# A change to a kernel

A Trainium2 kernel in Tile. Each change is traced through the code before it is run; then its result is given, and at the end why.

## The kernel

This version passes the check below. Parts that the changes do not touch are left out, as marked.

~~~python
import math
from contextlib import ExitStack, nullcontext
import concourse.bass as bass
import concourse.tile as tile
from concourse import mybir
from concourse.masks import make_identity
from concourse._compat import with_exitstack
F32 = mybir.dt.float32
F32R = mybir.dt.float32r
I32 = mybir.dt.int32
AF = mybir.ActivationFunctionType
ALU = mybir.AluOpType
AX = mybir.AxisListType
PSUM = bass.MemoryType.PSUM
P = 128
D = 512
KT = D // P
NB = 8
HB = 4
TOK = HB * P
NG = 8
NREP = 4
HD = 128
SQ = 32
NQ = P // SQ
IC = 1792
NI = IC // P
LN_EPS = 1e-5
RMS_EPS = 1e-5
def f32(ap):
    return ap.bitcast(F32)
@with_exitstack
def tile_layers(ctx: ExitStack, tc: tile.TileContext, t, out: bass.AP):
    nc = tc.nc
    def pool(stack, name, bufs, space=None, side="left"):
        kw = {"side": side}
        if space is not None:
            kw["space"] = space
        return stack.enter_context(tc.tile_pool(name=name, bufs=bufs, reuse_waits="tile", **kw))
    const = pool(ctx, "const", 1)
    stage = pool(ctx, "stage", 3)
    small = pool(ctx, "small", 3)
    big = pool(ctx, "big", 2)
    dram = ctx.enter_context(tc.tile_pool(name="dram", bufs=1, space=bass.MemoryType.DRAM))
# ... lines 45 to 48 left out
    def split_pool(h, lo, src):
        nc.gpsimd.tensor_scalar(h, src, 1.0, 1.0, ALU.mult, ALU.mult)
        nc.gpsimd.tensor_tensor(lo, src, f32(h), ALU.subtract)
    def split_fast(h, lo, src):
        nc.scalar.copy(h, src)
        nc.vector.tensor_tensor(lo, src, f32(h), ALU.subtract)
    def split_both(h, lo, src):
        nc.scalar.copy(h, src)
        nc.gpsimd.tensor_tensor(lo, src, f32(h), ALU.subtract)
    def load_split(dram_ap, h, lo, split, n=D):
        s = stage.tile([P, D], F32, name="wstage")
        nc.sync.dma_start(s[:, :n], dram_ap)
        split(h, lo, s[:, :n])
    def mm3(o, ah, al, bh, bl, start, stop):
        nc.tensor.matmul(o, ah, bl, start=start, stop=False)
        nc.tensor.matmul(o, ah, bh, start=False, stop=False)
        nc.tensor.matmul(o, al, bh, start=False, stop=stop)
    def layernorm_stats(x, keep=None):
        st = small.tile([P, 6], F32, name="bnst")
        nc.vector.bn_stats(st, x)
        mv, rstd = keep or (small.tile([P, 2], F32, name="mv"), small.tile([P, 1], F32, name="rstd"))
        nc.vector.bn_aggr(mv, st)
        nc.gpsimd.tensor_scalar(rstd, mv[:, 1:2], 1.0, LN_EPS, ALU.mult, ALU.add)
        nc.gpsimd.tensor_tensor(rstd, rstd, nhalf[:, 0:1], ALU.pow)
        return mv, rstd
    def layernorm_x(x, stats=None):
        mv, rstd = stats or layernorm_stats(x)
        xn = stage.tile([P, D], F32, name="xn", bufs=2)
        nc.vector.tensor_scalar(xn, x, mv[:, 0:1], rstd, ALU.subtract, ALU.mult)
        return xn
    def layernorm_t(xn, nh, nl, cols, ps_tr, extra=None):
        tp = ps_tr.tile([P, KT, P], F32, name="tr")
        for k in range(KT):
            nc.tensor.transpose(tp[:, k, :], xn[:, k * P : (k + 1) * P], ident)
        if nh is not None:
            layernorm_cut(tp, nh, nl, cols, extra)
        return tp
    def layernorm_cut(tp, nh, nl, cols, extra=None):
        nc.scalar.copy(nh[:, :, cols], tp)
        nc.vector.tensor_tensor(nl[:, :, cols], tp, f32(nh[:, :, cols]), ALU.subtract)
        if extra is not None:
            nc.scalar.copy(extra[:, :, cols], tp)
    def layernorm_T(hf, ps_tr, extra=None, keep=None):
        nh = big.tile([P, KT, TOK], F32R, name="xnT_h")
        nl = big.tile([P, KT, TOK], F32R, name="xnT_l")
        for b in range(HB):
            st = keep and layernorm_stats(xs[hf][:, b, :], keep(b))
            layernorm_t(layernorm_x(xs[hf][:, b, :], st), nh, nl, slice(b * P, (b + 1) * P), ps_tr, extra)
        return nh, nl
    xs = [const.tile([P, HB, D], F32, name=f"xs{hf}") for hf in range(2)]
# ... lines 99 to 101 left out
    kvp = pool(skv, "kvp", 2, side="right")
    s0 = ctx.enter_context(ExitStack())
    w0 = pool(s0, "w0", 1)
    l0 = pool(s0, "l0", 1)
    cTh = [cpool.tile([P, KT, TOK], F32R, name=f"cT_h{hf}") for hf in range(2)]
    cTl = [cpool.tile([P, KT, TOK], F32R, name=f"cT_l{hf}") for hf in range(2)]
    ps_kv = pool(skv, "ps_kv", 3, PSUM, "right")
    sln = skv.enter_context(ExitStack())
    ps_tr = pool(sln, "ps_tr", 2, PSUM, "right")
    ps_s = pool(s0, "ps_s", 1, PSUM)
    ps_mm = pool(s0, "ps_mm", 2, PSUM)
    wts = {}
    def tile_w0(nm):
        wts[nm] = tuple(
            w0.tile([P, KT, D], F32R, name=("wkf0_" if nm == "WkT" else "wq0_") + p) for p in "hl"
        )
    tile_w0("WqT")
    tile_w0("WkT")
    mvk = w0.tile([P, NB, 2], F32, name="mvk")
    rsk = w0.tile([P, NB], F32, name="rsk")
    vcol = w0.tile([P, KT], F32, name="vcol")
    ucol = w0.tile([P, KT], F32, name="ucol")
    usum = w0.tile([P, 1], F32, name="usum")
    trow = w0.tile([P, NB], F32, name="trow")
    def load_w0(nm, split):
        h, lo = wts[nm]
        for k in range(KT):
# ... lines 129 to 137 stand in the diff
            ps = ps_mm.tile([P, TOK], F32, name="mm")
            cols = slice(j * P, (j + 1) * P)
            for k in range(KT):
                mm3(
                    ps, w[0][:, k, cols], w[1][:, k, cols], src[0][:, k, :], src[1][:, k, :],
# ... lines 143 to 180 stand in the diff
        nc.gpsimd.tensor_tensor(trow[:, bs], trow[:, bs], rsk[:, bs], ALU.mult)
        sp = ps_s.tile([P, HB, P], F32, name="s")
        for b in range(HB):
            cols = slice(b * P, (b + 1) * P)
            for j in range(KT):
                nc.tensor.matmul(
                    sp[:, b, :], qT[:, j, cols], kT[:, j, cols], start=(j == 0), stop=(j == KT - 1)
                )
        nm = small.tile([P, HB], F32, name="nm")
        nc.vector.tensor_reduce(nm, sp, AX.X, ALU.max, negate=True)
        nms = l0.tile([P, HB], F32, name="nms")
        nc.vector.tensor_tensor(nms, nm, trow[:, bs], ALU.subtract)
        nc.vector.tensor_tensor(nms, nms, trow[:, bs], ALU.add)
        nc.vector.tensor_scalar(nms, nms, scale0, None, ALU.mult)
        pr = l0.tile([P, HB, P], F32, name="p0")
        sm = small.tile([P, HB], F32, name="sm")
        for b in range(HB):
            nc.scalar.activation(
                pr[:, b, :], sp[:, b, :], AF.Exp, bias=nms[:, b : b + 1], scale=scale0,
                accum_out=sm[:, b : b + 1],
# ... lines 201 to 203 left out
        yield
        tp = ps_tr.tile([P, HB, P], F32, name="tr")
        for b in range(HB):
            nc.tensor.transpose(tp[:, b, :], pr[:, b, :], ident)
        pTh = l0.tile([P, HB, P], F32R, name="p0T")
        pTl = l0.tile([P, HB, P], F32, name="p0").bitcast(F32R)
        nc.scalar.copy(pTh, tp)
        nc.vector.tensor_tensor(pTl, tp, f32(pTh), ALU.subtract)
        for b in range(HB):
            ch, cl = (l0.tile([P, D], F32R, name=f"cn_{p}", bufs=1) for p in "hl")
            load_split(t["ctx"][hf * HB + b], ch, cl, split_pool)
            ps = ps_mm.tile([P, D], F32, name="mm")
            mm3(ps, pTh[:, b, :], pTl[:, b, :], ch, cl, True, True)
            nc.vector.scalar_tensor_tensor(
                xt[:, b, :], ps, rs[:, b : b + 1], xt[:, b, :], ALU.mult, ALU.add
            )
        yield
        xf = l0.tile([P, KT, TOK], F32, name="qx", bufs=2)
        nh, nl = layernorm_T(hf, ps_tr, xf)
        for b in range(HB):
            nc.gpsimd.tensor_tensor(xt[:, b, :], xt[:, b, :], b0, ALU.add)
        yield
        agp = ps_s.tile([P, HB, P], F32, name="s")
        for b in range(HB):
# ... lines 228 to 234 stand in the diff
            gs, agp[:, :, 64:68], gb.unsqueeze(1).to_broadcast([P, HB, 4]), ALU.add
        )
        gm = l0.tile([P, HB], F32, name="gm")
        nc.vector.tensor_reduce(gm, gs, AX.X, ALU.max)
        ge = l0.tile([P, HB, 4], F32, name="ge")
        nc.vector.tensor_tensor(ge, gs, gm.unsqueeze(2).to_broadcast([P, HB, 4]), ALU.subtract)
        nc.scalar.activation(ge, ge, AF.Exp)
        gsum = l0.tile([P, HB], F32, name="gsum")
        nc.vector.tensor_reduce(gsum, ge, AX.X, ALU.add)
        nc.vector.reciprocal(gsum, gsum)
        nc.vector.tensor_tensor(ge, ge, gsum.unsqueeze(2).to_broadcast([P, HB, 4]), ALU.mult)
        top = l0.tile([P, HB], F32, name="top")
        nc.vector.tensor_reduce(top, ge, AX.X, ALU.max)
        rtop = l0.tile([P, HB], F32, name="rtop")
        nc.vector.reciprocal(rtop, top)
        fac = l0.tile([P, HB, 4], F32, name="fac")
        nc.vector.tensor_tensor(fac[:, :, 0], top, rtop, ALU.mult)
        hi = l0.tile([P, HB, 4], F32, name="ghi")
        lo_ = l0.tile([P, HB, 4], F32, name="glo")
# ... lines 254 to 260 left out
        nc.vector.tensor_tensor(
            fac[:, :, 1:4], fac[:, :, 1:4], fac[:, :, 0:1].to_broadcast([P, HB, 3]), ALU.mult
        )
        hm = l0.tile([P, HB, P], F32, name="p0")
        for j, (a, z) in enumerate(((0, 8), (8, 16), (16, 32), (32, 64))):
            nc.vector.tensor_tensor(
                hm[:, :, 64 + a : 64 + z], agp[:, :, a:z], fac[:, :, j : j + 1].to_broadcast([P, HB, z - a]),
                ALU.mult,
            )
        nc.scalar.copy(hm[:, :, 0:64].bitcast(F32R), hm[:, :, 64:128])
        nc.vector.tensor_tensor(
            hm[:, :, 64:128].bitcast(F32R), hm[:, :, 64:128], hm[:, :, 0:64], ALU.subtract
        )
        yield
        tp = ps_tr.tile([P, HB, P], F32, name="tr")
        for b in range(HB):
            nc.tensor.transpose(tp[:, b, :], hm[:, b, :], ident)
        hmT = l0.tile([P, HB, P], F32R, name="p0T")
        nc.scalar.copy(hmT, tp)
        wh, wl = wts["WT"]
        for b in range(HB):
            cols = slice(b * P, (b + 1) * P)
            ps = ps_mm.tile([P, D], F32, name="mm")
            for k in range(KT):
                mm3(ps, nh[:, k, cols], nl[:, k, cols], wh[:, k, :], wl[:, k, :], k == 0, False)
# ... lines 286 to 345 stand in the diff
        r = small.tile([P, 4], F32, name="rr" + kind)
        nc.gpsimd.tensor_tensor(r[:, :n], ms[:, :n], nhalf[:, :n], ALU.pow)
# ... lines 348 to 356 stand in the diff
            kT_d[g, hf] = dram.tile([P, NQ, HB * SQ], F32, name=f"kT_d{g}_{hf}")
            v_d[g, hf] = dram.tile([2, P, HB * HD], F32, name=f"v_d{g}_{hf}")
    kvw, kvo = {}, {}
    def kv_load(g):
        wst = kvw[g] = kvp.tile([P, KT, 2 * HD], F32, name="wkv", bufs=1)
        nc.sync.dma_start(wst, t["kvT"][g].rearrange("(k p) n -> p k n", p=P))
    def kv_cut(g):
        wst = kvw[g]
# ... lines 365 to 371 stand in the diff
                kvp.tile([P, HB, HD], F32, name="kn", bufs=1),
                kvp.tile([P, HB, HD], F32R, name="vh"),
# ... lines 374 to 398 stand in the diff
        nc.sync.dma_start(v_d[g, hf][0], f32(vh).rearrange("p b d -> p (b d)"))
        nc.sync.dma_start(v_d[g, hf][1], f32(vl).rearrange("p b d -> p (b d)"))
        kb = kvp.tile([P, NQ, HB, SQ], F32, name="kT", bufs=1)
        nc.vector.transpose(
            kb.rearrange("p j b a -> p b j a"), kn.rearrange("p b (j c) -> p b j c", c=SQ)
        )
        nc.sync.dma_start(kT_d[g, hf], kb.rearrange("p j b a -> p j (b a)"))
    def kv_group(g):
        kv_load(g)
        kv_cut(g)
        for hf in range(2):
# ... lines 410 to 416 stand in the diff
    su_sb = const.tile([P, NI, KT], F32, name="su_sb")
    sd_sb = const.tile([P, KT, NI], F32, name="sd_sb")
    l1s = ctx.enter_context(ExitStack())
    pst = pool(l1s, "pst", 5)
    pk = pool(l1s, "pk", 2)
    wk = pool(l1s, "wk", 2)
    pwq = pool(l1s, "pwq", 7)
    pv = pool(l1s, "pv", 2)
    ppr = pool(l1s, "ppr", 2)
    mask_sb = wk.tile([P, NQ, P], F32, name="mask_sb", bufs=1)
    MS = ("gate", "up", "down")
    zc = wk.tile([P, len(MS), NI, D // SQ], F32, name="zc", bufs=1)
    ps_q = pool(l1s, "ps_q", 2, PSUM)
    blocks = [(g, hf) for g in range(NG - 2) for hf in range(2)]
    blocks += [(NG - 2, 0), (NG - 1, 0), (NG - 1, 1), (NG - 2, 1)]
    wsets, wset = [], []
    for j, (g, hf) in enumerate(blocks):
        if j == 0 or blocks[j - 1][0] != g:
            wsets.append((g, HB * j))
        wset.append(len(wsets) - 1)
    NU = NG * NB
    xn1 = []
    wq, wo, kTt, vht, vlt = ({} for _ in range(5))
    qps, qss, rqs, qbs, pbs, q_d, p_d, qTs, sps, nms, sms, prs, tps, pTs, avs, aTs, pos = ({} for _ in range(17))
    staged, ready = {}, {}
    def load_dma(kind, v, k):
# ... lines 443 to 446 left out
        else:
            src = t["opT"][(g * NREP + k) * HD : (g * NREP + k + 1) * HD, :]
        nc.sync.dma_start(w, src)
    def wo_tiles(v):
        return tuple(pwo.tile([P, D], F32R, name=f"wo{v % 2}_{p}") for p in "hl")
    def load_cut(kind, v, k):
        if (kind, v, k) in ready:
            h, lo = ready[kind, v, k]
        else:
            h, lo = wo_tiles(v) if kind == "o" else (pwq.tile([P, D], F32R, name=f"wq_{p}") for p in "hl")
        src = staged.pop((kind, v, k))
        nc.scalar.copy(h, src)
        (nc.gpsimd if v else nc.vector).tensor_tensor(lo, src, f32(h), ALU.subtract)
        (wq if kind == "q" else wo)[v, k] = (h, lo)
    def k_load(g, hf):
        kTt[g, hf] = pk.tile([P, NQ, HB, SQ], F32, name="kT")
# ... lines 463 to 465 left out
    def v_load(g, hf):
        for i, (d, p) in enumerate(((vht, "h"), (vlt, "l"))):
            d[g, hf] = pv.tile([P, HB, HD], F32R, name=f"v{p}")
# ... lines 469 to 471 left out
    def q_mm(u, ks):
        j, i = divmod(u, HB)
        v, cols = wset[j], slice(i * P, (i + 1) * P)
        nh, nl = xn1[blocks[j][1]]
        if ks[0] == 0:
            qps[u] = ps_q.tile([P, D], F32, name="mm")
        for k in ks:
            mm3(qps[u], nh[:, k, cols], nl[:, k, cols], *wq[v, k], k == 0, k == KT - 1)
    def q_ssq(u):
        ssq = qss[u] = small.tile([P, NREP], F32, name="qssq")
        for r in range(NREP):
            junk = wk.tile([P, HD], F32, name="junkq", bufs=1)
            nc.scalar.activation(
                junk, qps[u][:, r * HD : (r + 1) * HD], AF.Square, accum_out=ssq[:, r : r + 1]
# ... lines 486 to 488 left out
    def q_turn(u):
        q = wk.tile([P, NREP, HD], F32, name="q", bufs=1)
        nc.vector.tensor_tensor(
            q, qps.pop(u).rearrange("p (r d) -> p r d", d=HD),
            rqs.pop(u).unsqueeze(2).to_broadcast([P, NREP, HD]), ALU.mult,
        )
        qb = qbs[u] = wk.tile([P, NQ, NREP, SQ], F32, name="qb", bufs=1)
# ... lines 496 to 498 left out
    def write(src, name):
        d = dram.tile([P, NQ, NREP * SQ], F32, name=name)
# ... lines 501 to 506 left out
    def q_read(u):
        qTs[u] = wk.tile([P, NQ, NREP * SQ], F32, name="qT", bufs=6)
        read(qTs[u], q_d[u])
    def s_mm(u):
        j, i = divmod(u, HB)
        sp = sps[u] = ps_s.tile([P, NQ, P], F32, name="s")
# ... lines 513 to 516 left out
    def s_max(u):
        sp = sps[u]
        nc.vector.tensor_tensor(sp, sp, mask_sb, ALU.add)
        nms[u] = small.tile([P, NQ], F32, name="nm")
        nc.vector.tensor_reduce(nms[u], sp, AX.X, ALU.max, negate=True)
    def s_exp(u):
        pr = prs[u] = ppr.tile([P, NQ, P], F32, name="pr")
        sm = sms[u] = small.tile([P, NQ], F32, name="sm")
        for r in range(NQ):
            nc.scalar.activation(
                pr[:, r, :], sps[u][:, r, :], AF.Exp, bias=nms[u][:, r : r + 1], accum_out=sm[:, r : r + 1]
            )
    def s_norm(u):
# ... lines 530 to 532 left out
        nc.gpsimd.tensor_tensor(pr, pr, rs.unsqueeze(2).to_broadcast([P, NQ, P]), ALU.mult)
    def p_turn(u):
        pb = pbs[u] = wk.tile([P, NQ, NQ, SQ], F32, name="pb", bufs=1)
# ... lines 536 to 543 left out
    def p_cut(u):
        ph, pl = pTs[u] = tuple(pat.tile([P, NREP, P], F32R, name=f"pT_{p}") for p in "hl")
        nc.scalar.copy(ph, tps[u])
        nc.gpsimd.tensor_tensor(pl, tps[u], f32(ph), ALU.subtract)
    def av_mm(u):
        j, i = divmod(u, HB)
        av = avs[u] = ps_o.tile([P, NQ, P], F32, name="o")
        vh, vl = vht[blocks[j]][:, i, :], vlt[blocks[j]][:, i, :]
        ph, pl = pTs[u]
        nc.tensor.matmul(av, vl, ph, start=True, stop=False)
        nc.tensor.matmul(av, vh, ph, start=False, stop=False)
        nc.tensor.matmul(av, vh, pl, start=False, stop=True)
    def av_hi(u):
        aTs[u] = tuple(pat.tile([P, NREP, P], F32R, name=f"aT_{p}") for p in "hl")
# ... lines 558 to 563 left out
    def o_mm(u):
# ... lines 565 to 567 left out
        for r in range(NREP):
            wh, wl = wo[wset[j], r]
# ... lines 570 to 581 left out
        wi = staged[m, c] = wk.tile([P, NREP, P], F32, name="qT", bufs=6).bitcast(I32).rearrange("p r c -> p (r c)")
# ... lines 583 to 602 left out
    def early_unit(m, g, c):
        i = len(fill)
        p, n = {"q": (ps_q, "mm"), "s": (ps_s, "s"), "t": (ps_tr, "tr"), "o": (ps_o, "o")}[BANKS[-1 - i]]
        ps = p.tile([P, D], F32, name=n)
# ... lines 607 to 616 left out
            et[m, c, g] = wk.tile([P, NREP, P], F32, name="qT", bufs=6).rearrange("p r c -> p (r c)")
# ... lines 618 to 626 left out
        if g == KT - 1:
            nextS.append((m, c))
    def early_sum(m, c):
        nc.gpsimd.tensor_tensor(et[m, c, 0], et[m, c, 0], et[m, c, 2], ALU.add)
    def early_tanh(c):
        early[c] = fth.tile([P, TOK], F32, name="the")
        nc.scalar.activation(early[c], et["gate", c, 0], AF.Tanh, scale=0.5)
    def early_gate(c):
        nc.vector.scalar_tensor_tensor(early[c], early[c], 1.0, et["gate", c, 0], ALU.add, ALU.mult)
    def early_up(c):
        nc.vector.scalar_tensor_tensor(early[c], early[c], 0.5, et["up", c, 0], ALU.mult, ALU.mult)
    def first_o(k):
        nc.scalar.copy(wo[0, k][0], staged["o", 0, k])
    def first_rest(k):
        h, lo = wo[0, k]
        (nc.vector if k in (1, 2) else nc.gpsimd).tensor_tensor(lo, staged.pop(("o", 0, k)), f32(h), ALU.subtract)
    tasks = {}
    def at(n, kind, fn, *a):
        tasks.setdefault((n, kind), []).append((fn, a))
    cuts = {("q", 1): (-6, -5, -4, 0), ("q", 8): (45, 48, 51, 52), ("o", 6): (44, 45, 46, 47), ("o", 7): (48, 49, 50, 51)}
    order = []
    for v, (g, u0) in enumerate(wsets[1:], 1):
        for kind, n0 in (("q", u0 - 11), ("o", u0 - 7)):
            order += [(n, kind, v, k) for k, n in enumerate(cuts.get((kind, v), range(n0, n0 + KT)))]
    for n, kind, v, k in sorted(order):
# ... lines 652 to 657 left out
    for j, (g, hf) in enumerate(blocks[1:], 1):
        at(HB * j - 6, "load", k_load, g, hf)
        at(HB * j - 5, "load", v_load, g, hf)
    for i in range(3 * NI):
# ... lines 662 to 688 left out
    def fillers(count):
        for _ in range(count):
            early_unit(*fill.pop(0))
    def norm_stats(b):
        xst[b] = layernorm_stats(xs[b // HB][:, b % HB, :])
    def norm_x(b):
        xnb[b] = layernorm_x(xs[b // HB][:, b % HB, :], xst[b])
    def norm_turn(b):
        hf, i = divmod(b, HB)
        if i == 0:
            xn2[hf] = tuple(big.tile([P, KT, TOK], F32R, name=f"xnT_{p}") for p in "hl")
        xnb[b] = layernorm_t(xnb[b], None, None, None, ps_tr)
    def norm_cut(b):
        hf, i = divmod(b, HB)
        layernorm_cut(xnb[b], *xn2[hf], slice(i * P, (i + 1) * P))
# ... lines 704 to 709 left out
    ROUND = HEAD + [
        (6, q_rms), (1, p_cut),
        (3, s_mm), (7, q_mm, range(KT)), "cut", (3, s_max), (3, s_exp), (6, q_turn), (6, q_write), (3, s_norm),
        (7, q_ssq), "sub", (0, o_mm), (1, av_mm), (3, p_turn), (3, p_write), "kv", "kvout", (0, o_add),
    ]
    ENTRY = [
        (5, q_read), (2, p_read), "load", "int", "store", "kv0", (0, av_cut), (1, p_cut), (6, q_rms),
        (3, s_mm), (7, q_mm, range(KT)), "cut", (3, s_max), (3, s_exp), (6, q_turn), (6, q_write),
        "cut1", (3, s_norm), "cut2", "sub", (0, o_mm), (1, av_mm), (1, av_hi), (7, q_ssq), (3, p_turn), (3, p_write), "kv",
# ... lines 719 to 737 left out
    def round_(n):
        seq = ROUND
        if n in (-2, -1):
            seq = ENTRY
        if n >= NU - 3 * HB:
            seq = LN
        if n >= NU - 7:
            seq = LATE
            at(n, "fill0", fillers, 0 if n == NU - 7 else 3)
            at(n, "fill1", fillers, 4 if n == NU - 7 else 1)
        if n > NU - HB:
            seq = LAST
        for it in seq:
            if callable(it):
                it()
            elif isinstance(it, str):
                for fn, a in tasks.get((n, it), []):
                    fn(*a)
            elif it[1] in (norm_stats, norm_x, norm_turn, norm_cut):
                if n + it[0] in norms:
# ... lines 758 to 766 stand in the diff
        nc.sync.dma_start(zc[i * SQ : (i + 1) * SQ].bitcast(I32).rearrange("p m c b -> p (m c b)"), t["zc"])
    nc.vector.tensor_copy(zc, zc.bitcast(I32))
    xn1.extend(layernorm_T(hf, ps_tr) for hf in range(2))
    sln.close()
    ps_s = pool(l1s, "ps_s1", 2, PSUM)
    for k in range(KT):
        load_cut("q", 0, k)
    for r in range(NREP):
        nc.sync.dma_start(mask_sb[r * SQ : (r + 1) * SQ], t["mask"].rearrange("(i a) c -> a i c", a=SQ))
    for g in range(4, NG - 2):
        kv_group(g)
    k_load(*blocks[0])
    v_load(*blocks[0])
    kv_load(NG - 2)
    kv_cut(NG - 2)
    kv_load(NG - 1)
    with tc.manual_schedule():
        for n, parts in zip(range(-7, -2), ((0, 1, 2), (3,), (4,), (5,), (6,))):
            for i in parts:
                g, hf = NG - 2 + i // 4, i // 2 % 2
                at(n, "kv0" if n < -3 else "kv", kv_part, g, hf, i % 2 * 2)
                if i % 2:
                    at(n, "kv0" if n < -3 else "kvout", kv_out, g, hf)
        at(-7, "kv0", kv_cut, NG - 1)
        at(-2, "kv", kv_part, NG - 1, 1, 2)
        at(-2, "kvout", kv_out, NG - 1, 1)
        def entry_done():
            nonlocal fth, pwo, pat, ps_tr, ps_o
# ... lines 795 to 798 left out
            ps_tr = pool(l1s, "ps_tr1", 2, PSUM)
# ... lines 800 to 822 left out
        for _ in range(2):
# ... lines 824 to 832 left out
    acc = fa.tile([P, KT, 2, TOK], F32, name="acc")
# ... lines 834 to 837 left out
    def unit(eng, wf, g, rhs, s, dst, first, hs=(0, 1)):
        ps = ps_f.tile([P, 2, TOK], F32, name="f")
        w = wf[:, g * P : (g + 1) * P]
        for hf in hs:
            rh, rl = rhs(hf)
            nc.tensor.matmul(ps[:, hf, :], w, rl, start=True, stop=False)
            nc.tensor.matmul(ps[:, hf, :], w, rh, start=False, stop=True)
        sl = slice(hs[0], hs[-1] + 1)
        ps, dst = ps[:, sl, :], dst[:, sl, :]
        if first:
            nc.scalar.activation(dst, ps, AF.Copy, scale=s)
        elif eng == "P":
            nc.vector.scalar_tensor_tensor(ps, ps, s, dst, ALU.mult, ALU.add)
            return ps
        elif eng == "A":
            a2 = fa.tile([P, 2, TOK], F32, name="tmp", bufs=4)[:, sl, :]
            nc.scalar.activation(a2, ps, AF.Copy, scale=s)
            nc.gpsimd.tensor_tensor(dst, dst, a2, ALU.add)
        else:
            nc.vector.scalar_tensor_tensor(dst, ps, s, dst, ALU.mult, ALU.add)
# ... lines 858 to 860 left out
    def up_unit(m, g, c):
        s_sb = sg_sb if m == "gate" else su_sb
# ... lines 863 to 866 left out
        if g == a:
            gu[m, g] = fp.tile([P, 2, TOK], F32, name=f"{m}{g}", bufs=2)
# ... lines 869 to 874 left out
    def merge(m, c):
        a, b = (part(gu[m, g], c) for g in (0, 2))
        late(c).tensor_tensor(a, a, b, ALU.add)
    def silu(c):
        ga = part(gu["gate", 0], c)
        ths[c] = fh.tile([P, 2, TOK], F32, name="th", bufs=3)
        th = part(ths[c], c)
        nc.scalar.activation(th, ga, AF.Silu)
    def gated(c):
        th = hts[c] = ths.pop(c)
        up = upf.pop(c)
        nc.vector.tensor_tensor(part(th, c), part(th, c), part(gu["up", 0], c) if up is None else up, ALU.mult)
    def cast(c):
        th = hts[c]
        hh, hl = (fh.tile([P, 2, TOK], F32R, name=f"h_{p}") for p in "hl")
        if c < NE and c != ORDER[-1]:
            nc.scalar.copy(hh[:, 0, :], early[c])
        nc.scalar.copy(part(hh, c), part(th, c))
        hts[c] = (th, hh, hl)
    def rest(c):
        th, hh, hl = hts[c]
        if c < NE and c != ORDER[-1]:
            late(c).tensor_tensor(hl[:, 0, :], early[c], f32(hh[:, 0, :]), ALU.subtract)
        late(c).tensor_tensor(part(hl, c), part(th, c), part(f32(hh), c), ALU.subtract)
# ... lines 899 to 901 left out
    def down_unit(o, c, hs=None, eng=None):
        if o == 0 and hs != (1,):
            wfs["down", c] = weights("down", c)
        hh, hl = first_h if hs == (0,) else hts[c][1:]
        if eng is None:
            eng = "A" if o in on_act(c) else "V"
        unit(
            eng, wfs["down", c], o, lambda hf: (hh[:, hf, :], hl[:, hf, :]),
            sd_sb[:, o, c : c + 1], acc[:, o], c == ORDER[0], hs or (0, 1),
        )
    first_h = []
    def first_half():
        c = ORDER[-1]
        first_h.extend(fh.tile([P, 1, TOK], F32R, name=f"h1_{p}", bufs=1) for p in "hl")
        nc.scalar.copy(first_h[0][:, 0, :], early[c])
        nc.gpsimd.tensor_tensor(first_h[1][:, 0, :], early[c], f32(first_h[0][:, 0, :]), ALU.subtract)
    ORDER = [c for i in range(NE - 1) for c in (NE + i, i + 1)] + list(range(2 * NE - 1, NI)) + [0]
    DOWN = iter([(o, c) for c in ORDER[:-1] for o in (0, 1, 3, 2)])
    def emit(seq, i):
        c = ORDER[i] if i < NI else NI
        for it in seq.split():
            k, j = it[0], it[1:]
            if k in "gu" and c < NI:
# ... lines 925 to 928 left out
            elif k == "d":
                down_unit(*next(DOWN))
            elif k in "SHCL" and c < NI:
                {"S": silu, "H": gated, "C": cast, "L": rest}[k](c)
    for i in range(NI - 1):
        if i == NI - 6:
            first_half()
        a = f"a{i - NI + 5} " if i >= NI - 5 else ""
# ... lines 937 to 940 left out
        elif i < NI - 2:
# ... lines 942 to 945 left out
    with tc.manual_schedule(engines={ET.PE, ET.DVE, ET.Activation, ET.Pool}):
        c = ORDER[-1]
        def downs(engs):
            for e in engs:
                down_unit(*next(DOWN), eng=e)
# ... lines 951 to 955 left out
        downs("A")
# ... lines 957 to 970 left out
        def turn(hf, b, engs):
            xt = xs[hf]
            tp = ps_f.tile([P, 2, TOK], F32, name="f")
            for i in range(2):
                cols = slice((b + i) * P, (b + i + 1) * P)
                for o in range(KT):
                    nc.tensor.transpose(tp[:, i, o * P : (o + 1) * P], acc[:, o, hf, cols], ident)
            for i, e in enumerate(engs):
                x = xt[:, b + i, :]
                if e == "A":
                    a2 = fa.tile([P, 2, TOK], F32, name="tmp", bufs=4)[:, 0, :]
                    nc.scalar.copy(a2, tp[:, i, :])
                    nc.gpsimd.tensor_tensor(x, a2, x, ALU.add)
                else:
                    nc.vector.tensor_tensor(x, tp[:, i, :], x, ALU.add)
# ... lines 986 to 990 left out
        turn(1, 0, "AV")
        turn(1, 2, "VV")
def kernel(**inputs):
    import numpy as np
    import concourse.bacc as bacc
    from concourse.bass_utils import run_bass_kernel_spmd
    g = {k: np.asarray(v) for k, v in inputs.items()}
    kp = g["L1_xattn_k_proj_w"].T.reshape(D, NG, HD)
    vp = g["L1_xattn_v_proj_w"].T.reshape(D, NG, HD)
    lay = {
        "x": g["x"],
        "ctx": g["ctx_4096"],
        "ctxT": g["ctx_4096"].reshape(NB * P, D).T,
        "mask": g["mask_1x1xSxS2_ff0"].reshape(P, P),
        "WqT": g["L0_xattn_Wq"].T,
        "WkT": g["L0_xattn_Wk"].T,
        "Wq": g["L0_xattn_Wq"],
        "Wk": g["L0_xattn_Wk"],
        "bq": g["L0_xattn_bq"].reshape(1, D),
# ... lines 1010 to 1018 stand in the diff
        "opT": g["L1_xattn_o_proj_w"].T,
# ... lines 1020 to 1030 stand in the diff
    lay["zc"] = np.stack(zs).reshape(3, NI, D // SQ, SQ).transpose(3, 0, 1, 2).reshape(SQ, 3 * NI * D // SQ)
    lay = {k: np.ascontiguousarray(v) for k, v in lay.items()}
    nc = bacc.Bacc("TRN2", target_bir_lowering=False, num_devices=1)
    aps, arrays = {}, {}
    for k, a in lay.items():
        arrays[f"in_{k}"] = a
        aps[k] = nc.dram_tensor(f"in_{k}", a.shape, mybir.dt.from_np(a.dtype), kind="ExternalInput").ap()
    o = nc.dram_tensor("out_0", (NB, P, D), F32, kind="ExternalOutput").ap()
    with tile.TileContext(nc, schedule_with_timeline_sim=True) as tc:
        tile_layers(tc, aps, o)
    r = run_bass_kernel_spmd(nc, [arrays], core_ids=[0])
    return r.results[0]["out_0"]
~~~

## The check

Each version is built for the chip and then run in the instruction-level simulator with its race detector on. The run must end, and the outputs must be finite and agree with the reference within bounds. A version can fail by a data race, a semaphore race, a deadlock, NaN or inf, wrong values, a read of memory that it has not written, or a refusal by the build. The simulator fills memory that was never written with NaN and refuses most reads of bytes that still belong to an earlier tile. Tile gives a tile its slot at its first write; tiles of one tag take their slots in the order in which the code first writes them, while other ready work may be reordered; a deadlock over slots is found when the kernel is built.

## Change 1, to the kernel above

~~~diff
--- before.py
+++ after.py
@@ -129,9 +129,8 @@
             load_split(t[nm][k * P : (k + 1) * P, :], h[:, k, :], lo[:, k, :], split)
     b0 = w0.tile([P, D], F32, name="b0")
     gb = w0.tile([P, 4], F32, name="gb")
-    ag = w0.tile([P, KT, P], F32, name="ag")
+    ag = w0.tile([P, KT, 68], F32, name="ag")
     bTh, bTl = (w0.tile([P, D], F32R, name=f"bT_{p}") for p in "hl")
-    nc.vector.memset(ag[:, :, 68:128], 0.0)
     scale0 = 1.0 / math.sqrt(D)
     def proj_T(w, src, bias, dst):
         for j in range(KT):
@@ -143,38 +142,15 @@
                     k == 0, k == KT - 1,
                 )
             nc.scalar.activation(dst[:, j, :], ps, AF.Identity, bias=bias[:, j : j + 1])
-    def weight_product():
-        wq_, wk_ = wts["WqT"], wts["WkT"]
-        pss = [ps_mm.tile([P, D], F32, name="mm") for _ in range(2)]
-        pss += [ps_kv.tile([P, 2, 2 * HD], F32, name="kv").rearrange("p a b -> p (a b)") for _ in range(2)]
-        for k in range(KT):
-            for j, ps in enumerate(pss):
-                cols = slice(j * P, (j + 1) * P)
-                mm3(
-                    ps, wq_[0][:, k, cols], wq_[1][:, k, cols], wk_[0][:, k, :], wk_[1][:, k, :],
-                    k == 0, k == KT - 1,
-                )
-        mh, ml = (l0.tile([P, KT, D], F32, name="qx", bufs=2).bitcast(F32R) for _ in range(2))
-        for j, ps in enumerate(pss):
-            split_fast(mh[:, j, :], ml[:, j, :], ps)
-        wts["M"] = mh, ml
+    def dot(junk, a, b, o):
+        nc.vector.scalar_tensor_tensor(junk, a, 1.0, b, ALU.mult, ALU.mult, accum_out=o)
     def layer0(hf):
         xt = xs[hf]
-        xn = layernorm_T(
-            hf, ps_tr, keep=lambda b: (mvk[:, hf * HB + b, :], rsk[:, hf * HB + b : hf * HB + b + 1])
-        )
-        if hf == 0:
-            weight_product()
-        yield
-        kT = c_st[hf]
-        qT = w0.tile([P, KT, TOK], F32R, name="wkf0_" + "hl"[hf]).bitcast(F32)
-        proj_T(wts["M"], xn, vcol, qT)
-        yield
+        kT, qT = c_st[hf], qTs0[hf]
         bs = slice(hf * HB, (hf + 1) * HB)
         for b in range(hf * HB, (hf + 1) * HB):
             w = stage.tile([P, D], F32, name="wstage")
-            nc.gpsimd.tensor_tensor(w, xt[:, b - hf * HB, :], u_bc, ALU.mult)
-            nc.scalar.activation(w, w, AF.Identity, accum_out=trow[:, b : b + 1])
+            dot(w, xt[:, b - hf * HB, :], u_bc, trow[:, b : b + 1])
         tm = small.tile([P, HB], F32, name="tm")
         nc.gpsimd.tensor_scalar(tm, mvk[:, bs, 0], usum, None, ALU.mult)
         nc.gpsimd.tensor_tensor(trow[:, bs], trow[:, bs], tm, ALU.subtract)
@@ -228,7 +204,7 @@
             cols = slice(b * P, (b + 1) * P)
             for k in range(KT):
                 nc.tensor.matmul(
-                    agp[:, b, :], xf[:, k, cols], ag[:, k, :], start=(k == 0), stop=(k == KT - 1)
+                    agp[:, b, 0:68], xf[:, k, cols], ag[:, k, :], start=(k == 0), stop=(k == KT - 1)
                 )
         gs = l0.tile([P, HB, 4], F32, name="gs")
         nc.vector.tensor_tensor(
@@ -286,60 +262,6 @@
             nc.tensor.matmul(ps, hmT[:, b, :], bTl, start=False, stop=False)
             nc.tensor.matmul(ps, hmT[:, b, :], bTh, start=False, stop=True)
             nc.vector.tensor_tensor(xt[:, b, :], ps, xt[:, b, :], ALU.add)
-    wk_st, wq_st = (l0.tile([P, KT, D], F32, name="qx", bufs=2) for _ in range(2))
-    for k in range(KT):
-        rows = slice(k * P, (k + 1) * P)
-        nc.sync.dma_start(wq_st[:, k, :], t["Wq"][rows, :])
-        nc.sync.dma_start(wk_st[:, k, :], t["Wk"][rows, :])
-    for b in range(HB):
-        nc.sync.dma_start(xs[0][:, b, :], t["x"][b])
-    bq_bc, bk_bc = (l0.tile([P, D], F32R, name=f"cn_{p}", bufs=1).bitcast(F32) for p in "hl")
-    wkT_st, wqT_st = (l0.tile([P, KT, D], F32, name="k0T", bufs=2) for _ in range(2))
-    for b_bc, b_, w_st, w_ in ((bq_bc, "bq", wkT_st, "WkT"), (bk_bc, "bk", wqT_st, "WqT")):
-        nc.sync.dma_start(b_bc, t[b_].to_broadcast([P, D]))
-        for k in range(KT):
-            nc.sync.dma_start(w_st[:, k, :], t[w_][k * P : (k + 1) * P, :])
-    for k in range(KT):
-        for nm, st_ in (("WqT", wq_st), ("WkT", wk_st)):
-            split_fast(wts[nm][0][:, k, :], wts[nm][1][:, k, :], st_[:, k, :])
-    A, B = layer0(0), layer0(1)
-    next(A)
-    for b_bc, w_st, col in ((bq_bc, wkT_st, vcol), (bk_bc, wqT_st, ucol)):
-        for k in range(KT):
-            nc.vector.scalar_tensor_tensor(w_st[:, k, :], w_st[:, k, :], 1.0, b_bc, ALU.mult, ALU.mult, accum_out=col[:, k : k + 1])
-    u_d = dram.tile([1, D], F32, name="u_d")
-    nc.sync.dma_start(u_d.rearrange("o (k p) -> p (o k)", p=P), ucol)
-    for b in range(HB):
-        nc.sync.dma_start(xs[1][:, b, :], t["x"][HB + b])
-    u_bc = l0.tile([P, HB, P], F32R, name="p0T").bitcast(F32).rearrange("p b c -> p (b c)")
-    nc.sync.dma_start(u_bc, u_d.to_broadcast([P, D]))
-    nc.vector.tensor_reduce(usum, u_bc, AX.X, ALU.add)
-    c_st = [l0.tile([P, KT, TOK], F32, name="k0T", bufs=2) for _ in range(2)]
-    for hf in range(2):
-        for k in range(KT):
-            nc.sync.dma_start(c_st[hf][:, k, :], t["ctxT"][k * P : (k + 1) * P, hf * TOK : (hf + 1) * TOK])
-            (split_both if hf else split_fast)(cTh[hf][:, k, :], cTl[hf][:, k, :], c_st[hf][:, k, :])
-    nc.sync.dma_start(b0, t["ffn_b"].to_broadcast([P, D]))
-    nc.sync.dma_start(gb, t["gate_b"].to_broadcast([P, 4]))
-    nc.sync.dma_start(ag[:, :, 0:64], t["AT"].rearrange("(k p) r -> p k r", p=P))
-    nc.sync.dma_start(ag[:, :, 64:68], t["gwT"].rearrange("(k p) r -> p k r", p=P))
-    bs = stage.tile([P, D], F32, name="wstage")
-    nc.sync.dma_start(bs[0:64, :], t["BT"])
-    nc.sync.dma_start(bs[64:128, :], t["BT"])
-    split_pool(bTh, bTl, bs)
-    next(B)
-    next(A)
-    tile_w0("WT")
-    load_w0("WT", split_pool)
-    next(B)
-    done = False
-    order = [A, B]
-    while order:
-        for it in list(order):
-            try:
-                next(it)
-            except StopIteration:
-                order.remove(it)
     def rms_factor(ssq, n, kind):
         ms = small.tile([P, 4], F32, name="ms" + kind)
         nc.gpsimd.tensor_scalar(ms[:, :n], ssq, 1.0 / HD, RMS_EPS, ALU.mult, ALU.add)
@@ -348,9 +270,6 @@
         return r
     wqn = const.tile([P, HD], F32, name="wqn")
     wkn = const.tile([P, HD], F32, name="wkn")
-    nc.sync.dma_start(wqn, t["qnw"].to_broadcast([P, HD]))
-    nc.sync.dma_start(wkn, t["knw"].to_broadcast([P, HD]))
-    nc.vector.scalar_tensor_tensor(wkn, wkn, 1.0 / math.sqrt(HD), wqn, ALU.mult, ALU.mult)
     kT_d, v_d = {}, {}
     for g in range(NG):
         for hf in range(2):
@@ -365,7 +284,7 @@
         wh, wl = kvw[g] = tuple(kvp.tile([P, KT, 2 * HD], F32R, name=f"wkv_{p}") for p in "hl")
         for k in range(KT):
             split_fast(wh[:, k, :], wl[:, k, :], wst[:, k, :])
-    def kv_part(g, hf, b0_):
+    def kv_part(g, hf, b0_, ps=None):
         wh, wl = kvw[g]
         if b0_ == 0:
             kvo[g, hf] = (
@@ -374,25 +293,30 @@
                 kvp.tile([P, HB, HD], F32R, name="vl"),
             )
         kn, vh, vl = kvo[g, hf]
-        ps = ps_kv.tile([P, 2, 2 * HD], F32, name="kv")
-        for i in range(2):
-            cols = slice((b0_ + i) * P, (b0_ + i + 1) * P)
-            for k in range(KT):
-                mm3(
-                    ps[:, i, :], cTh[hf][:, k, cols], cTl[hf][:, k, cols], wh[:, k, :], wl[:, k, :],
-                    k == 0, k == KT - 1,
-                )
+        if ps is None:
+            ps = ps_kv.tile([P, 2, 2 * HD], F32, name="kv")
+            for i in range(2):
+                cols = slice((b0_ + i) * P, (b0_ + i + 1) * P)
+                for k in range(KT):
+                    mm3(
+                        ps[:, i, :], cTh[hf][:, k, cols], cTl[hf][:, k, cols], wh[:, k, :], wl[:, k, :],
+                        k == 0, k == KT - 1,
+                    )
+            both = [(slice(b0_, b0_ + 2), ps)]
+            ps = [ps[:, i, :] for i in range(2)]
+        else:
+            both = [(slice(b0_ + i, b0_ + i + 1), ps[i].unsqueeze(1)) for i in range(2)]
         ssq = small.tile([P, 2], F32, name="kssq")
         for i in range(2):
             junk = small.tile([P, HD], F32, name="junk", bufs=2)
-            nc.scalar.activation(junk, ps[:, i, 0:HD], AF.Square, accum_out=ssq[:, i : i + 1])
-        bs = slice(b0_, b0_ + 2)
-        nc.scalar.copy(vh[:, bs, :], ps[:, :, HD:])
-        nc.vector.tensor_tensor(vl[:, bs, :], ps[:, :, HD:], f32(vh[:, bs, :]), ALU.subtract)
+            nc.scalar.activation(junk, ps[i][:, 0:HD], AF.Square, accum_out=ssq[:, i : i + 1])
+        for bs, pp in both:
+            nc.scalar.copy(vh[:, bs, :], pp[:, :, HD:])
+            nc.vector.tensor_tensor(vl[:, bs, :], pp[:, :, HD:], f32(vh[:, bs, :]), ALU.subtract)
         rk = rms_factor(ssq, 2, "k")
         for i in range(2):
             nc.vector.scalar_tensor_tensor(
-                kn[:, b0_ + i, :], ps[:, i, 0:HD], rk[:, i : i + 1], wkn, ALU.mult, ALU.mult
+                kn[:, b0_ + i, :], ps[i][:, 0:HD], rk[:, i : i + 1], wkn, ALU.mult, ALU.mult
             )
     def kv_out(g, hf):
         kn, vh, vl = kvo.pop((g, hf))
@@ -410,7 +334,155 @@
             for b0_ in (0, 2):
                 kv_part(g, hf, b0_)
             kv_out(g, hf)
-    for g in range(4):
+    c_st = [l0.tile([P, KT, TOK], F32, name="k0T", bufs=2) for _ in range(2)]
+    wk_st, wq_st = (l0.tile([P, KT, D], F32, name="qx", bufs=2) for _ in range(2))
+    bq_bc, bk_bc = (l0.tile([P, D], F32R, name=f"cn_{p}", bufs=1).bitcast(F32) for p in "hl")
+    wkT_st = big.tile([P, KT, D], F32, name="xnT_h")
+    wqT_st = big.tile([P, KT, D], F32, name="xnT_l")
+    xnT0 = [tuple(big.tile([P, KT, TOK], F32R, name=f"xnT_{p}") for p in "hl") for _ in range(1)]
+    u_d = dram.tile([1, D], F32, name="u_d")
+    qTs0 = [None, None]
+    def load_c(hf, k):
+        nc.sync.dma_start(c_st[hf][:, k, :], t["ctxT"][k * P : (k + 1) * P, hf * TOK : (hf + 1) * TOK])
+    def stats(b):
+        layernorm_stats(xs[b // HB][:, b % HB, :], (mvk[:, b, :], rsk[:, b : b + 1]))
+    xnb0 = {}
+    def normed(b):
+        xnb0[b] = layernorm_x(xs[b // HB][:, b % HB, :], (mvk[:, b, :], rsk[:, b : b + 1]))
+    def turned(b):
+        xnb0[b] = layernorm_t(xnb0[b], None, None, None, ps_tr)
+    def cut0(b):
+        layernorm_cut(xnb0[b], *xnT0[b // HB], slice(b % HB * P, (b % HB + 1) * P))
+    def turns(b):
+        turned(b)
+        cut0(b)
+    def column(w_st, b_bc, col, k):
+        nc.gpsimd.tensor_tensor(w_st[:, k, :], w_st[:, k, :], b_bc, ALU.mult)
+        nc.scalar.activation(w_st[:, k, :], w_st[:, k, :], AF.Identity, accum_out=col[:, k : k + 1])
+    with tc.manual_schedule():
+        w0_st = kvw[0] = kvp.tile([P, KT, 2 * HD], F32, name="wkv", bufs=1)
+        for k in range(KT):
+            nc.sync.dma_start(w0_st[:, k, :], t["kvT"][0][k * P : (k + 1) * P, :])
+            load_c(0, k)
+        for k in range(KT):
+            rows = slice(k * P, (k + 1) * P)
+            nc.sync.dma_start(wq_st[:, k, :], t["Wq"][rows, :])
+            nc.sync.dma_start(wk_st[:, k, :], t["Wk"][rows, :])
+        for b in range(HB):
+            nc.sync.dma_start(xs[0][:, b, :], t["x"][b])
+        nc.sync.dma_start(wqn, t["qnw"].to_broadcast([P, HD]))
+        nc.sync.dma_start(wkn, t["knw"].to_broadcast([P, HD]))
+        nc.sync.dma_start(bq_bc, t["bq"].to_broadcast([P, D]))
+        wh, wl = kvw[0] = tuple(kvp.tile([P, KT, 2 * HD], F32R, name=f"wkv_{p}") for p in "hl")
+        banks = [ps_kv.tile([P, 2, 2 * HD], F32, name="kv")[:, 0, :] for _ in range(3)]
+        banks.append(ps_s.tile([P, HB, P], F32, name="s")[:, 0:2, :].rearrange("p a b -> p (a b)"))
+        for k in range(KT):
+            split_fast(wh[:, k, :], wl[:, k, :], w0_st[:, k, :])
+            split_fast(cTh[0][:, k, :], cTl[0][:, k, :], c_st[0][:, k, :])
+            for b, ps in enumerate(banks):
+                cols = slice(b * P, (b + 1) * P)
+                mm3(ps, cTh[0][:, k, cols], cTl[0][:, k, cols], wh[:, k, :], wl[:, k, :], k == 0, k == KT - 1)
+        kv_load(1)
+        for k in range(KT):
+            nc.sync.dma_start(wkT_st[:, k, :], t["WkT"][k * P : (k + 1) * P, :])
+        for b in range(HB):
+            nc.sync.dma_start(xs[1][:, b, :], t["x"][HB + b])
+        for k in range(KT):
+            load_c(1, k)
+        nc.sync.dma_start(bk_bc, t["bk"].to_broadcast([P, D]))
+        for k in range(KT):
+            nc.sync.dma_start(wqT_st[:, k, :], t["WqT"][k * P : (k + 1) * P, :])
+        wq_, wk_ = wts["WqT"], wts["WkT"]
+        for k in range(KT):
+            split_fast(wq_[0][:, k, :], wq_[1][:, k, :], wq_st[:, k, :])
+            (split_both if k > 1 else split_fast)(wk_[0][:, k, :], wk_[1][:, k, :], wk_st[:, k, :])
+        mh, ml = wts["M"] = tuple(l0.tile([P, KT, D], F32, name="qx", bufs=2).bitcast(F32R) for _ in range(2))
+        def product(j, ks):
+            if ks[0] == 0:
+                pm[j] = ps_mm.tile([P, D], F32, name="mm")
+            cols = slice(j * P, (j + 1) * P)
+            for k in ks:
+                mm3(pm[j], wq_[0][:, k, cols], wq_[1][:, k, cols], wk_[0][:, k, :], wk_[1][:, k, :], k == 0, k == KT - 1)
+        def product_cut(j):
+            split_fast(mh[:, j, :], ml[:, j, :], pm[j])
+        pm = {}
+        product(0, range(KT))
+        nc.vector.scalar_tensor_tensor(wkn, wkn, 1.0 / math.sqrt(HD), wqn, ALU.mult, ALU.mult)
+        for b0_ in (0, 2):
+            kv_part(0, 0, b0_, banks[b0_ : b0_ + 2])
+        stats(0)
+        stats(1)
+        product_cut(0)
+        product(1, range(KT))
+        kv_out(0, 0)
+        stats(2)
+        stats(3)
+        normed(0)
+        normed(1)
+        product_cut(1)
+        kv_cut(1)
+        product(2, range(KT))
+        turns(0)
+        turns(1)
+        normed(2)
+        normed(3)
+        for k in range(KT):
+            column(wkT_st, bq_bc, vcol, k)
+        product_cut(2)
+        product(3, (0, 1))
+        turns(2)
+        product(3, (2, 3))
+        turns(3)
+        product_cut(3)
+        for b in range(HB):
+            stats(HB + b)
+        kv_part(1, 0, 0)
+        qTs0[0], qTs0[1] = (w0.tile([P, KT, TOK], F32R, name="wkf0_" + p).bitcast(F32) for p in "hl")
+        for k in range(KT):
+            split_both(cTh[1][:, k, :], cTl[1][:, k, :], c_st[1][:, k, :])
+        normed(HB)
+        normed(HB + 1)
+        proj_T(wts["M"], xnT0[0], vcol, qTs0[0])
+        for k in range(KT):
+            column(wqT_st, bk_bc, ucol, k)
+        nc.sync.dma_start(u_d.rearrange("o (k p) -> p (o k)", p=P), ucol)
+        xnT0.append(tuple(big.tile([P, KT, TOK], F32R, name=f"xnT_{p}") for p in "hl"))
+        turns(HB)
+        normed(HB + 2)
+        turns(HB + 1)
+        normed(HB + 3)
+        u_bc = l0.tile([P, HB, P], F32R, name="p0T").bitcast(F32).rearrange("p b c -> p (b c)")
+        nc.sync.dma_start(u_bc, u_d.to_broadcast([P, D]))
+        turns(HB + 2)
+        turns(HB + 3)
+    proj_T(wts["M"], xnT0[1], vcol, qTs0[1])
+    nc.vector.tensor_reduce(usum, u_bc, AX.X, ALU.add)
+    A, B = layer0(0), layer0(1)
+    nc.sync.dma_start(b0, t["ffn_b"].to_broadcast([P, D]))
+    nc.sync.dma_start(gb, t["gate_b"].to_broadcast([P, 4]))
+    nc.sync.dma_start(ag, t["agT"].rearrange("p (k r) -> p k r", r=68))
+    bs = stage.tile([P, D], F32, name="wstage")
+    nc.sync.dma_start(bs[0:64, :], t["BT"])
+    nc.sync.dma_start(bs[64:128, :], t["BT"])
+    split_pool(bTh, bTl, bs)
+    tile_w0("WT")
+    load_w0("WT", split_pool)
+    order = [A, B]
+    while order:
+        for it in list(order):
+            try:
+                next(it)
+            except StopIteration:
+                order.remove(it)
+    for b0_ in (0, 2):
+        kv_part(0, 1, b0_)
+    kv_out(0, 1)
+    kv_part(1, 0, 2)
+    kv_out(1, 0)
+    for b0_ in (0, 2):
+        kv_part(1, 1, b0_)
+    kv_out(1, 1)
+    for g in range(2, 4):
         kv_group(g)
     s0.close()
     sg_sb = const.tile([P, NI, KT], F32, name="sg_sb")
@@ -758,9 +830,9 @@
                     it[1](norms[n + it[0]])
             elif 0 <= n + it[0] < NU:
                 it[1](n + it[0], *it[2:])
-    nc.sync.dma_start(sg_sb, t["gsT"].rearrange("(c p) g -> p c g", p=P))
-    nc.sync.dma_start(su_sb, t["usT"].rearrange("(c p) g -> p c g", p=P))
-    nc.sync.dma_start(sd_sb, t["dsT"].rearrange("(c p) g -> p c g", p=P))
+    nc.sync.dma_start(sg_sb, t["gsT"].rearrange("p (c g) -> p c g", g=KT))
+    nc.sync.dma_start(su_sb, t["usT"].rearrange("p (c g) -> p c g", g=KT))
+    nc.sync.dma_start(sd_sb, t["dsT"].rearrange("p (c g) -> p c g", g=NI))
     for k in range(KT):
         load_dma("q", 0, k)
     for i in range(NQ):
@@ -1010,9 +1082,8 @@
         "bk": g["L0_xattn_bk"].reshape(1, D),
         "WT": g["L0_ffn_W"].T,
         "ffn_b": g["L0_ffn_b"].reshape(1, D),
-        "AT": g["L0_ffn_A"].T,
+        "agT": np.concatenate([g["L0_ffn_A"], g["L0_ffn_gate_w"]]).reshape(68, KT, P).transpose(2, 1, 0).reshape(P, KT * 68),
         "BT": g["L0_ffn_B"].T,
-        "gwT": g["L0_ffn_gate_w"].T,
         "gate_b": g["L0_ffn_gate_b"].reshape(1, 4),
         "qpT": g["L1_xattn_q_proj_w"].T,
         "kvT": np.concatenate([kp, vp], axis=2).transpose(1, 0, 2),
@@ -1020,11 +1091,11 @@
         "qnw": g["L1_xattn_q_norm_w"].reshape(1, HD),
         "knw": g["L1_xattn_k_norm_w"].reshape(1, HD),
         "gate_w": g["L1_ffn_gate_w"].reshape(KT, P, NI, P).transpose(2, 1, 0, 3).reshape(NI * P, D),
-        "gsT": g["L1_ffn_gate_s"].T,
+        "gsT": g["L1_ffn_gate_s"].reshape(KT, NI, P).transpose(2, 1, 0).reshape(P, NI * KT),
         "up_w": g["L1_ffn_up_w"].reshape(KT, P, NI, P).transpose(2, 1, 0, 3).reshape(NI * P, D),
-        "usT": g["L1_ffn_up_s"].T,
+        "usT": g["L1_ffn_up_s"].reshape(KT, NI, P).transpose(2, 1, 0).reshape(P, NI * KT),
         "down_w": g["L1_ffn_down_w"],
-        "dsT": g["L1_ffn_down_s"].T,
+        "dsT": g["L1_ffn_down_s"].reshape(NI, KT, P).transpose(2, 1, 0).reshape(P, KT * NI),
     }
     zs = [g[f"L1_ffn_{m}_z"].reshape(KT, NI, P).transpose(1, 0, 2).reshape(NI, D) for m in ("gate", "up")]
     zs.append(g["L1_ffn_down_z"])
~~~

### Trace

1. Hunks in order.
- H1: `ag` shrinks to [P,KT,68]; the memset of columns 68:128 goes.
- H2: `weight_product` goes, `dot` is added, and `layer0` takes `c_st[hf]` and `qTs0[hf]`. `trow` is filled by a Vector `accum_out`, with a "wstage" tile as junk.
- H3: the matmul output becomes `agp[:, b, 0:68]` in `ps_s`.
- H4: the old prologue is removed (tags qx, k0T, cn_, p0T).
- H5: the `wqn`/`wkn` loads move.
- H6: `kv_part` accepts ready PSUM views `ps`.
- H7: new prologue under `tc.manual_schedule()`. It touches tags k0T, qx, cn_h/l, xnT_h/l (`big`, bufs=2), wkv (bufs=1), wkv_h/l (bufs=2), kv (3 banks), s (1 bank), mm (2), tr (2), xn (2), wkf0_h/l (bufs=1), kn (bufs=1). The kv work is reordered.
- H8/H10: scale tables are pre-laid on the host.
- H9: `agT` replaces `AT` and `gwT`.

2. `ag` and `agp`. The readers are `agp[:, :, 64:68]` and `agp[:, :, a:z]` with z ≤ 64, so all reads lie inside 0:68. Block b starts at byte 512·b of one bank. `start=(k == 0)` opens block b after block b−1 has finished k=3, and the Trainium skill, PSUM — Partial Sum Buffer, says this clears bits but not data. On the host, `reshape(68, KT, P).transpose(2,1,0)` gives [p,k,r] = W[r, k·128+p], the old layout with rows 64:68 as the gate. The removed memset carried no wait that anything else used.

3. Scales. The old `gsT` rearrange needs `gate_s.T` of shape [1792,4], so `gate_s` is [4,1792]. The new value is [p,c,g] = s[g, c·128+p], which is equal. For `down_s.T` of shape [512,14], `sd_sb[p,c,g]` = s[g, c·128+p], and `reshape(NI,KT,P).transpose(2,1,0)` yields exactly that with `g=NI`.

4. `banks`. These are three kv tiles plus the one s tile, each [P,256] fp32 and each its own bank, so four open groups never share a zero region. Bank b takes `cols` b, and `kv_part(0,0,2,banks[2:4])` writes `kn[:,2]` and `kn[:,3]` from banks 2 and 3. The readers are Scalar and Vector only. `wkn` is scaled in the line just before the first `kv_part`. The s tile is released before the `sp` of `layer0`.

5. Do the xnT slots cycle? Each of the tags xnT_h and xnT_l has 2 slots.
- xnT_h, first writes: `wkT_st` (DMA), `xnT0[0][0]` at `turns(0)`, `xnT0[1][0]` at `turns(4)`. The third needs `wkT_st` released, and its last readers, `column(wkT_st, ...)`, precede it.
- xnT_l: `wqT_st`, `xnT0[0][1]`, then `xnT0[1][1]` at `turns(4)`. `column(wqT_st, ...)` k=0..3 stand before it, as does `proj_T` on `xnT0[0]`.
- The `layernorm_T` of A takes a slot freed by then (on xnT_h, the one freed by `xnT0[0]`), and B's takes the one freed by the second `proj_T`. Neither tag can cycle.

6. Tag qx, 2 slots. `wq_st` and `wk_st` are both fully split before `product_cut(0)` first writes `mh` and `ml`. The two `xf` tiles then need `mh`/`ml` released by `proj_T(..., qTs0[1])`. That call needs `xnT0[1]`, `vcol` and the slot wkf0_l, none of which depends on `layer0`.

7. wkf0 and wq0. `qTs0[0]` takes wkf0_h and `qTs0[1]` takes wkf0_l after `product(3,(2,3))`, the last reader of `wk_`. `tile_w0("WT")` reuses wq0_ after the same point. The declaration order `wk_st, wq_st` matches the loads: `wq_st` gets "Wq" and feeds `wq_`.

8. The sync queue in manual order: can a DMA block it for ever? `kv_load(1)` needs wkv (bufs=1), freed by the k=3 split of `w0_st`, whose inputs were issued earlier. The `kv_out(0,0)` stores wait on `kv_part` results whose loads all precede them. The `u_d` store waits on `ucol`, whose `bk_bc` and `wqT_st` loads come earlier. `u_bc` is the first p0T tile and reads `u_d` after its store. Each wait points backwards in the code.

9. xn and tr, 2 slots each.
- `normed(0)`, `normed(1)` fill xn; `turns(0)`, `turns(1)` free it; `normed(2)`, `normed(3)` refill.
- `normed(4)`, `normed(5)` follow `turns(2)`, `turns(3)`.
- `normed(6)` follows `turns(4)`, and `normed(7)` follows `turns(5)`.
- Each tr tile is cut at once by `cut0`.
- `stats(4..7)` precede `normed(4)` and write `mvk`/`rsk` for b=4..7. On Vector, every `normed` waits only on a transpose whose inputs were produced earlier.

10. Tag mm. `pm[0..2]` are each cut before two more tiles are opened. `pm[3]` is held across `turns(2)`, whose transposes write a tr bank, so the group in the mm bank keeps its bits. `proj_T` then alternates the two slots.

11. kv weights and `kn`: is there a cycle outside the manual block? wkv_h/l have 2 slots, holding group 0 and, after `kv_cut(1)`, group 1. `kn` has `bufs=1`. The order of first writes on that tag is:
- `kvo[0,0]` at `kv_part(0,0,0)`, released by the transpose in `kv_out(0,0)`.
- `kvo[1,0]` at `kv_part(1, 0, 0)`, inside the manual block, writing `kn[:,0]` and `kn[:,1]`. It now holds the only slot.
- `kvo[0,1]` at `kv_part(0, 1, 0)`, after `layer0`, which needs that same slot.

`kvo[1,0]`'s `kn` is released only by `kv_out(1, 0)`, after `kv_part(1, 0, 2)`, and both are written later in the code than `kv_part(0,1,·)`.

12. Can the scheduler run `kv_part(1,0,2)` ahead, since these lines are outside `manual_schedule`? Its new tiles must then be first written in tag order. It takes a `ps_kv` tile of tag kv. In code order that tag runs: banks ×3, T4 for (1,0,0), T5 for (0,1,0), T6 for (0,1,2), T7 for (1,0,2).
- There are 3 slots, and T4 is released after its reads in the manual block.
- T5 and T6 get slots and their matmuls run. They stay held because their `kn` writes wait.
- T7 gets the third slot, so PSUM does not close the cycle.

13. The other tags of that call.
- kssq (`small`, bufs=3): the tiles for (0,1,0), (0,1,2) and (1,0,2) are each freed by the `ms` op, which does not need `kn`. junk frees at once.
- "rrk" has 3 slots. The tiles of (0,1,0) and (0,1,2) are held by the blocked `kn` writes, and the third slot serves (1,0,2).
- vh/vl have 2 slots each, held by `kvo[1,0]` and `kvo[0,1]`, so no third is needed yet.
- `kb` (tag kT, `bufs=1`) is first written in the order `kv_out(0,0)`, `kv_out(0,1)`, `kv_out(1,0)`.

14. Following `kb`. `nc.vector.transpose(kb..., kn...)` in `kv_out(1,0)` is the last reader of `kvo[1,0]`'s `kn` and the first write of its `kb`. By tag order it must come after the first write of `kb` in `kv_out(0,1)`. That transpose reads `kvo[0,1]`'s `kn`, whose first write in `kv_part(0,1,0)` waits for the single kn slot. That slot is held until the transpose of `kv_out(1,0)`. The cycle is closed: transpose(1,0) → transpose(0,1) → `kn` write (0,1) → release of `kn` (1,0) → transpose(1,0).

15. Remaining places. `dot` has all operands in SBUF at partition 0, and `u_bc` is written before `layer0` starts. In `column`, GpSimd works on SBUF only, and `bq_bc`/`bk_bc` are loaded first. No pool gains a tag, since the staging tiles reuse existing ones of 8 KiB per partition.

16. Weighing. Layouts, PSUM groups and the manual block trace clean. The `kn`/`kT` cycle of steps 11 to 14 follows from `bufs=1` on both tags and from first writes in code order, so it holds on every schedule. A slot deadlock is found at build, before any simulated access. The forecast is a deadlock reported by the build.

Verdict before the run: it deadlocks (chance of passing: 6 in 100).

### Result

The version deadlocked.

~~~text
DeadlockException: Deadlock detected!
Tile kn_1318 (needed by I-1357, InstTensorScalarPtr from kernel.py::318) is waiting for a slot of tag 'kn' (without tag= or offset=, a tile's tag is its name) of pool 'kvp' (bufs=1); all of that tag's slots are held by kn_492.
Tile wkv_2133 (needed by I-2134, InstDMACopy from kernel.py::281) is waiting for a slot of tag 'wkv' (without tag= or offset=, a tile's tag is its name) of pool 'kvp' (bufs=1); all of that tag's slots are held by wkv_1709.
Tile wkv_h_1711 (needed by I-1713, InstTensorCopy from kernel.py::53) is waiting for a slot of tag 'wkv_h' (without tag= or offset=, a tile's tag is its name) of pool 'kvp' (bufs=2); all of that tag's slots are held by wkv_h_1531, wkv_h_392.
Tile kv_1486 (needed by I-1487, InstMatmult from kernel.py::63) is waiting for a slot of tag 'kv' (without tag= or offset=, a tile's tag is its name) of pool 'ps_kv' (bufs=3); all of that tag's slots are held by kv_1321, kv_1359, kv_1448.
If the tiles on a line above must be live at the same time, raise bufs= for their tag or give some of them another tag.
  line 1110, in kernel: with tile.TileContext(nc, schedule_with_timeline_sim=True) as tc:
~~~

## Trying a fix

Steps 11 to 14 found it: kn_1318 is `kvo[0,1]`'s, kn_492 is `kvo[1,0]`'s. The wkv, wkv_h and kv lines wait behind them. The repair must finish and store block (1, 0) before (0, 1) starts; reordering needs no space, unlike a second kn buffer.

~~~diff
--- before.py
+++ after.py
@@ -475,9 +475,9 @@
             except StopIteration:
                 order.remove(it)
+    kv_part(1, 0, 2)
+    kv_out(1, 0)
     for b0_ in (0, 2):
         kv_part(0, 1, b0_)
     kv_out(0, 1)
-    kv_part(1, 0, 2)
-    kv_out(1, 0)
     for b0_ in (0, 2):
         kv_part(1, 1, b0_)
~~~

The transpose in `kv_out(1, 0)` now precedes the first writes of both `kn` and `kb` for (0, 1), so each wait points backwards. Both weight pairs stay live, and group 0's is still freed before group 1's; vh and vl need two slots at most. No buffer is added. What remains is a wrong value or race that the build error hid, in code the trace found clean. Chance of passing: 87 in 100.

The patched version passed the check.

The patched version passed: its build ends and its values agree. It was not run on a chip. The patch cures the fault for the check and keeps all of the change, giving up only the planned order of blocks (0, 1) and (1, 0). "The repair must finish and store block (1, 0)" is too strong: the transpose releases `kn`, not the stores, and `bufs=2` for `kn` would also break the cycle if space allows.

## Why change 1 failed

The deciding rule comes from the check: tiles of one tag are first written in code order. So the last reader of a `bufs=1` tile must not itself wait, through the order of another tag, for the next tile of the first tag. The message does not print that second edge, which is read from the code. Before the change, `kv_group` called `kv_out(g, hf)` before the next `kn` was written.

On a chip. The build stops while the instructions are being ordered, so no program exists and nothing reaches a chip.

The trace in hindsight. Steps 11 and 14 decided it. The message confirms the `kn` wait but not the `kb` edge. Step 12 fits the kv line: by their numbers the held tiles are likely those of (0,1,0), (0,1,2) and (1,1,0), so the tile of (1,0,2) had its slot and gave it back.

Step 1 numbers ten hunks where the diff has eleven: `kv_part` is changed in two, so the new prologue is the eighth hunk and the later numbers are one too low.

Step 15 says "the staging tiles reuse existing ones of 8 KiB per partition"; `bq_bc` and `bk_bc` are [P, D] at 4 bytes, 2 KiB per partition, and `w0_st` is 4 KiB; the [P, KT, D] and [P, KT, TOK] tiles are 8 KiB.

Step 16 rests the cycle on "`bufs=1` on both tags". Only the one slot of `kn` counts: the first writes of tag kT keep code order with any number of slots, so a second kT slot would leave the cycle closed.

Two smaller slips do no harm. Step 7 says that the declaration order `wk_st, wq_st` "matches the loads", but the loads write `wq_st` first, and a tile takes its slot at its first write. Step 9 says that every `normed` "waits only on a transpose"; each also waits for the `rstd` that GpSimd writes, earlier in the code.

Step 3 inferred the scale shapes from the old rearranges, since the inputs are not printed. The patched version moves only two calls and passes, so the simulator showed no second fault behind the deadlock.

To carry over. When calls that fill and drain the tiles of a tag with N slots are interleaved, list the first writes of that tag in code order and check that each tile's last reader stands before the first write of the Nth tile after it. If it does not, check whether anything makes that reader wait for that write, for instance its data, a slot, the written order on its engine under `tc.manual_schedule()`, or, as here, the order of another tag in which it makes a first write.
